# A change to a kernel

A Trainium2 kernel in Tile for eight cores. Each change is traced through the code before it is run; then its result is given, and at the end why.

## The inputs

From the reference program:

~~~python
kernel_name = 'mk_adj_preln_d2_adj_r2_7ee320'
~~~

The reference program's inputs, by name, type and shape, before any split over the cores:

~~~text
x: bfloat16 [8192, 128]
adj: bfloat16 [8192, 8192]
L0_gnn_W: bfloat16 [128, 128]
L0_gnn_b: bfloat16 [128]
L1_gnn_gcn_w: bfloat16 [128, 128]
L1_gnn_gcn_b: bfloat16 [128]
L1_gnn_ln_g: bfloat16 [128]
L1_gnn_ln_b: bfloat16 [128]
L1_gnn_w_in: bfloat16 [128, 512]
L1_gnn_conv_w: bfloat16 [256, 4]
L1_gnn_conv_b: bfloat16 [256]
L1_gnn_w_xp: bfloat16 [256, 40]
L1_gnn_w_dt: bfloat16 [8, 256]
L1_gnn_b_dt: bfloat16 [256]
L1_gnn_A_log: bfloat16 [256, 16]
L1_gnn_D_skip: bfloat16 [256]
L1_gnn_w_out: bfloat16 [256, 128]
~~~

## The kernel

This version passes the check below. Lines that stand in the diff are not repeated here, as marked.

~~~python
from collections import deque
import numpy as np
import concourse.bass as bass
import concourse.tile as tile
from concourse import mybir
from concourse.masks import make_identity
BF = mybir.dt.bfloat16
F32 = mybir.dt.float32
AF = mybir.ActivationFunctionType
ALU = mybir.AluOpType
PSUM = bass.MemoryType.PSUM
def input_shard_spec():
    return {}
def kernel(tc, ins, outs):
    nc = tc.nc
    V, S, G, T = nc.vector, nc.scalar, nc.gpsimd, nc.tensor
    x, adj, out = ins["x"], ins["adj"], outs[0]
    W0, b0 = ins["L0_gnn_W"], ins["L0_gnn_b"]
    gcn_w, gcn_b = ins["L1_gnn_gcn_w"], ins["L1_gnn_gcn_b"]
    ln_g, ln_b = ins["L1_gnn_ln_g"], ins["L1_gnn_ln_b"]
    w_in, conv_w, conv_b = ins["L1_gnn_w_in"], ins["L1_gnn_conv_w"], ins["L1_gnn_conv_b"]
    w_xp, w_dt, b_dt = ins["L1_gnn_w_xp"], ins["L1_gnn_w_dt"], ins["L1_gnn_b_dt"]
# ... lines 23 to 29 stand in the diff
    rv = [nc.dram_tensor(f"rv{b}", [4, 16, 8, 128], BF, kind="Internal") for b in range(8)]
    bcr = [nc.dram_tensor(f"bcr{b}", [32, 8, 128], BF, kind="Internal") for b in range(8)]
    oall = [nc.dram_tensor(f"oall{b}", [8, 128, 128], BF, kind="Internal") for b in range(8)]
    mask_c = nc.inline_tensor(np.array([[0.0]] + [[1.0]] * 7, np.float32))
    per = tc.alloc_tile_pool(name="per", bufs=1)
    big = tc.alloc_tile_pool(name="big", bufs=1)
    BB = 64 * 128 * 2
    adjT = [big.tile([128, 64, NB[w] * 128], BF, name=f"adjT{w}", offset=waves[w][0] * BB) for w in range(NW)]
    haloT = per.tile([128, 64, 24], BF, name="haloT")
    h2all = per.tile([128, 8, 1024], BF, name="h2all")
    x1 = per.tile([128, 8, 128], F32, name="x1")
    ident = per.tile([128, 128], BF, name="ident")
    identf = per.tile([128, 128], F32, name="identf")
    yr = [per.tile([128, 2, 128], BF, name=f"yr{b}") for b in range(8)]
    drecv = [y[0:8, :, :].rearrange("p h t -> p (h t)").bitcast(F32) for y in yr]
    epsc = per.tile([128, 2], F32, name="epsc")
    WT = per.tile([128, 128], BF, name="WT")
    gw = per.tile([128, 128], BF, name="gw")
    b0bc = per.tile([128, 128], BF, name="b0bc")
    Wk = per.tile([128, 4, 256], BF, name="Wk")
    wz = per.tile([128, 256], BF, name="wz")
    wxp = per.tile([128, 2, 40], BF, name="wxp")
    wbc = per.tile([128, 2, 32], BF, name="wbc")
    wdt = per.tile([8, 256], BF, name="wdt")
    wo = per.tile([128, 2, 128], BF, name="wo")
    vec = per.tile([128, 14], F32, name="vec")
    vb = per.tile([128, 9], BF, name="vb")
    Asc = per.tile([128, 4], F32, name="Asc")
    mask = per.tile([128, 1], F32, name="mask")
    selY = per.tile([128, 32], BF, name="selY")
    Cm = per.tile([128, 128], BF, name="Cm")
    J1 = per.tile([128, 128], BF, name="J1")
    dinv_own = per.tile([128, 8], F32, name="dinv_own")
    dinv = per.tile([128, 8, 8], F32, name="dinv")
    h3h = per.tile([128, 24], BF, name="h3h")
    SO = 7 * BB
    wnat = big.tile([128, 128], BF, name="wnat", offset=SO)
    wxc = big.tile([128, 256], BF, name="wxc", offset=SO + 256)
    cwb = big.tile([128, 1024], BF, name="cwb", offset=SO + 768)
    av = big.tile([128, 4], BF, name="av", offset=SO + 2816)
    ae = big.tile([128, 4], F32, name="ae", offset=SO + 2848)
    gb, gv, bv = vec[:, 0:1], vec[:, 1:2], vec[:, 2:3]
    cb, ncb, zb, nzb, bdt, Dk = vec[:, 3:5], vec[:, 5:7], vec[:, 7:9], vec[:, 9:11], vec[:, 11:13], vb[:, 5:7]
    hp = tc.alloc_tile_pool(name="hp", bufs=1)
    hall = hp.tile([128, 8, 1024], BF, name="hall")
    xo = hp.tile([128, 8, 128], BF, name="xo")
# ... lines 76 to 82 stand in the diff
        V.memset(epsc[:, 0:1], 1e-5)
        V.memset(epsc[:, 1:2], 1e-9)
        V.memset(J1[:], 1.0 / 128)
        def rstd(dst, src, eps):
            S.activation(dst, src, AF.Ln, bias=epsc[:, 0:1] if eps == 1e-5 else epsc[:, 1:2])
            S.activation(dst, dst, AF.Exp, scale=-0.5)
        lp = tc.alloc_tile_pool(name="ln0", bufs=1)
        xv = x[:, :].rearrange("(b c p) m -> c p b m", c=8, p=128)
        nc.sync.dma_start(out=xo[:], in_=xv[bass.ds(pid, 1)].rearrange("c p b m -> (c p) b m"))
        def layer0_norm():
            st = lp.tile([128, 8, 6], F32, name="st")
            mv = lp.tile([128, 8, 2], F32, name="mv")
            nb = lp.tile([128, 8], F32, name="nb")
            for b in range(8):
                V.bn_stats(out=st[:, b, :], in_=xo[:, b, :])
                V.bn_aggr(out=mv[:, b, :], in_=st[:, b, :])
            rstd(mv[:, :, 1], mv[:, :, 1], 1e-5)
            V.scalar_tensor_tensor(nb[:], mv[:, :, 0], -1.0, mv[:, :, 1], op0=ALU.mult, op1=ALU.mult)
            for b in range(8):
                S.activation(h0[:, b, :], xo[:, b, :], AF.Relu, bias=nb[:, b:b + 1], scale=mv[:, b, 1:2])
            inc = cc.remote_dma_broadcast_einops(hall[:], h0[:].rearrange("p b f -> p (b f)"),
# ... lines 104 to 110 stand in the diff
            q.dma_start(out=wxc[:], in_=w_in[:, 0:256])
            q.dma_start(out=wz[:], in_=w_in[:, 256:512])
            q.dma_start(out=gw[:], in_=gcn_w[:, :])
            q.dma_start(out=wxp[:], in_=w_xp[:, :].rearrange("(h p) c -> p h c", h=2))
# ... lines 115 to 121 stand in the diff
            q.dma_start(out=vb[:, 3:5], in_=conv_b[:].rearrange("(h p) -> p h", h=2))
            q.dma_start(out=vb[:, 5:7], in_=D_skip[:].rearrange("(h p) -> p h", h=2))
            q.dma_start(out=vb[:, 7:9], in_=b_dt[:].rearrange("(h p) -> p h", h=2))
# ... lines 125 to 133 stand in the diff
            cwv = cwb[:].rearrange("p (c k) -> p k c", k=4)
            for k in range(4):
                G.tensor_tensor(Wk[:, k, :], wxc[:], cwv[:, k, :], op=ALU.mult)
            for h in range(2):
                for w in range(2):
                    G.tensor_copy(wbc[:, h, :].rearrange("p (g w i) -> p w g i", g=4, w=2)[:, w, :, :],
                                  wxp[:, h, 8 + 16 * w:24 + 16 * w].rearrange("p (g i) -> p g i", g=4))
            G.tensor_tensor(Cm[:], ident[:], J1[:], op=ALU.subtract)
            idv = ident[:].rearrange("p (g d) -> p g d", g=4)
            G.tensor_add(selY[:], idv[:, 0, :], idv[:, 1, :])
            G.tensor_add(selY[:], selY[:], idv[:, 2, :])
            G.tensor_add(selY[:], selY[:], idv[:, 3, :])
            G.tensor_copy(vec[:, 0:3], vb[:, 0:3])
            G.tensor_copy(bdt, vb[:, 7:9])
            S.activation(ae[:], av[:], AF.Exp)
            G.tensor_scalar(Asc[:], ae[:], -1.0, 0.0, op0=ALU.mult, op1=ALU.add)
        def setup_bias(ps):
            lb = vb[:, 2:3]
            for h in range(2):
                for tap in range(4):
                    T.matmul(ps[:, h:h + 1], lhsT=Wk[:, tap, h * 128:(h + 1) * 128], rhs=lb, start=(tap == 0), stop=(tap == 3))
            for h in range(2):
                T.matmul(ps[:, 2 + h:3 + h], lhsT=wz[:, h * 128:(h + 1) * 128], rhs=lb, start=True, stop=True)
            V.tensor_tensor(cb, ps[:, 0:2], vb[:, 3:5], op=ALU.add)
            V.tensor_copy(zb, ps[:, 2:4])
            V.tensor_scalar(ncb, cb, -1.0, 0.0, op0=ALU.mult, op1=ALU.add)
            V.tensor_scalar(nzb, zb, -1.0, 0.0, op0=ALU.mult, op1=ALU.add)
        adv = adj[:, :].rearrange("(b c p) m -> c b p m", c=8, p=128)
        adh = adj[:, :].rearrange("(a q) m -> a q m", q=128)
        acc0 = tc.alloc_tile_pool(name="acc0", bufs=1, space=PSUM)
        a0 = acc0.tile([128, 8, 128], F32, name="a0")
        npool = tc.alloc_tile_pool(name="nat", bufs=5)
        sm = tc.alloc_tile_pool(name="sm", bufs=2)
        tps = tc.alloc_tile_pool(name="tp", bufs=2, space=PSUM)
        dps = tc.alloc_tile_pool(name="dps", bufs=2, space=PSUM)
        def hblk(c, b):
            return hall[:, c, b * 128:(b + 1) * 128]
        def arhs(q, b):
            w, j = wof[b]
            return adjT[w][:, q, j * 128:(j + 1) * 128]
        started = set()
        def mm0(s, ib):
            for c in range(8):
                bank = ib // 4
                first = bank not in started
                started.add(bank)
                T.matmul(a0[:, ib, :], lhsT=hblk(c, s), rhs=arhs(s * 8 + c, ib),
                         start=first, stop=(s == 7 and c == 7), skip_group_check=True)
        pend = deque()
        def drain(n):
            while pend and n > 0:
                mm0(*pend.popleft())
                n -= 1
        dps_t = {}
        dsums = {}
# ... lines 189 to 202 stand in the diff
            acc = dsums[b][:, kc:kc + 1]
            jk = x1[:].rearrange("p b f -> p (b f)").bitcast(BF)
            if kc == 3:
                V.tensor_scalar(jk[:, 0:512], nt[:, 0:512], 1.0, 0.0, op0=ALU.mult, op1=ALU.add, accum_out=dsums[b][:, 3:4])
                d2 = sm.tile([128, 1], F32, name="dp2")
                dsums[b, 2] = d2
# ... lines 209 to 230 stand in the diff
            dsend = sm.tile([1, 128], F32, name="dsend")
            V.tensor_copy(dsend[:], dr[0:1, 0:128])
            inc = cc.remote_dma_broadcast_einops(drecv[b], dsend[:], remote_sem=sems[1 + b],
                                                 repeat="R p c -> S (R p) c")
            cc.wait_inc(sems[1 + b], inc, acquire=[drecv[b]])
        def recv_d(b):
            dr = dps_t[b]
            T.transpose(dr[:, 128:136], drecv[b], identf[0:8, 0:8])
            V.tensor_copy(dinv[:, b, :], dr[:, 128:136])
            for c in range(8):
                V.tensor_scalar(hblk(c, b), hblk(c, b), dinv[:, b, c:c + 1], 0.0, op0=ALU.mult, op1=ALU.add)
            if b == 7:
                return
            for s in range(b + 1):
# ... lines 245 to 311 stand in the diff
                sl = slice(p * 256, p * 256 + 256)
# ... lines 313 to 377 stand in the diff
                for j in range(nb_):
# ... lines 379 to 393 stand in the diff
                                       op0=ALU.add, op1=ALU.mult)
            dbc = ps.tile([128, 2, 256], F32, name="dbc", tag="D")
            for h in range(2):
                T.matmul(dbc[0:8, 0, 0:n], lhsT=wxp[:, h, 0:8], rhs=u[:, h, 0:nb_, :], start=(h == 0), stop=(h == 1))
            for h in range(2):
                T.matmul(dbc[0:32, 1, 0:n], lhsT=wbc[:, h, :], rhs=u[:, h, 0:nb_, :], start=(h == 0), stop=(h == 1))
# ... lines 400 to 521 stand in the diff
    per.release()
~~~

## The check

Each version is built for the chip and then run in the instruction-level simulator with its race detector on. The run must end, and the outputs must be finite and agree with the reference within bounds. A version can fail by a data race, a semaphore race, a deadlock, NaN or inf, wrong values, a read of memory that it has not written, or a refusal by the build. The simulator fills memory that was never written with NaN and refuses most reads of bytes that still belong to an earlier tile. Tile gives a tile its slot at its first write; tiles of one tag take their slots in the order in which the code first writes them, while other ready work may be reordered; a deadlock over slots is found when the kernel is built.

## Change 1, to the kernel above

~~~diff
--- before.py
+++ after.py
@@ -23,7 +23,7 @@
     A_log, D_skip, w_out = ins["L1_gnn_A_log"], ins["L1_gnn_D_skip"], ins["L1_gnn_w_out"]
     S.preload_act_table_set("natural_log_exp_and_others")
     pid = nc.sync.partition_id()
-    waves = [[0], [1, 2], [3, 4], [5, 6], [7]]
+    waves = [[0], [1], [2, 3], [4, 5], [6, 7]]
     NW = len(waves)
     wof = {b: (w, j) for w, bl in enumerate(waves) for j, b in enumerate(bl)}
     NB = [len(bl) for bl in waves]
@@ -76,7 +76,7 @@
     h0 = hp.tile([128, 8, 128], BF, name="h0")
     shared = [hall[:], h2all[:]] + [y[:] for y in yr]
     shared += [t[:, :, :, :] for t in rv] + [t[:, :, :] for t in bcr] + [t[:, :, :] for t in oall]
-    with tc.collective(replica_groups=[list(range(8))], shared_outs=shared, sems=13 + 4 * 8) as cc:
+    with tc.collective(replica_groups=[list(range(8))], shared_outs=shared, sems=13 + 4 * 8) as cc, tc.manual_schedule():
         sems = list(cc.sems)
         make_identity(nc, ident[:])
         make_identity(nc, identf[:])
@@ -104,7 +104,7 @@
                                                  remote_sem=sems[0], repeat="R p c -> S p R c")
             cc.wait_inc(sems[0], inc, acquire=[hall[:]])
         def load_weights():
-            q = nc.sync
+            q = nc.gpsimd
             q.dma_start(out=wnat[:], in_=W0[:, :])
             q.dma_start(out=b0bc[:], in_=b0[:].unsqueeze(0).to_broadcast([128, 128]))
             q.dma_start(out=cwb[:], in_=conv_w[:, :].rearrange("c k -> (c k)").unsqueeze(0).to_broadcast([128, 1024]))
@@ -115,7 +115,7 @@
             q.dma_start(out=wdt[:], in_=w_dt[:, :])
             q.dma_start(out=wo[:], in_=w_out[:, :].rearrange("(h p) c -> p h c", h=2))
         def load_vecs():
-            q = nc.sync
+            q = nc.gpsimd
             q.dma_start(out=vb[:, 0:1], in_=gcn_b[:].unsqueeze(1))
             q.dma_start(out=vb[:, 1:2], in_=ln_g[:].unsqueeze(1))
             q.dma_start(out=vb[:, 2:3], in_=ln_b[:].unsqueeze(1))
@@ -125,9 +125,9 @@
             Av = A_log[:, :].rearrange("(h s p) (g i) -> s h g p i", h=2, s=8, g=4)
             for g in range(4):
                 for h in range(2):
-                    q.dma_start(out=av[g * 32 + h * 16:g * 32 + h * 16 + 16, :],
+                    nc.sync.dma_start(out=av[g * 32 + h * 16:g * 32 + h * 16 + 16, :],
                                 in_=Av[bass.ds(pid, 1), h, g, :, :].rearrange("s p i -> (s p) i"))
-            q.dma_start(out=mask[:], in_=mask_c[bass.ds(pid, 1), :].to_broadcast([128, 1]))
+            nc.sync.dma_start(out=mask[:], in_=mask_c[bass.ds(pid, 1), :].to_broadcast([128, 1]))
         def setup_compute(ps):
             T.transpose(ps[:, 0:64].bitcast(BF), wnat[:], ident[:])
             V.tensor_copy(WT[:], ps[:, 0:64].bitcast(BF))
@@ -189,14 +189,14 @@
         def load(b, kc):
             nt = npool.tile([128, 2048], BF, name="nt")
             cs = slice(kc * 2048, kc * 2048 + 2048)
-            if b < 8:
-                nc.sync.dma_start(out=nt[:], in_=adv[bass.ds(pid, 1), b, :, cs].rearrange("a p m -> (a p) m"))
-            else:
-                nc.sync.dma_start(out=nt[0:3, :], in_=adh[bass.ds((pid + 63) % 64, 1), 125:128, cs].rearrange("a p m -> (a p) m"))
-                for bb in range(1, 8):
-                    nc.sync.dma_start(out=nt[3 * bb:3 * bb + 3, :],
-                                      in_=adh[bass.ds(pid + 8 * bb - 1, 1), 125:128, cs].rearrange("a p m -> (a p) m"))
+            nc.sync.dma_start(out=nt[:], in_=adv[bass.ds(pid, 1), b, :, cs].rearrange("a p m -> (a p) m"))
             return nt
+        hnat = big.tile([24, 8192], BF, name="hnat", offset=6 * BB)
+        def load_halo():
+            nc.sync.dma_start(out=hnat[0:3, :], in_=adh[bass.ds((pid + 63) % 64, 1), 125:128, :].rearrange("a p m -> (a p) m"))
+            for bb in range(1, 8):
+                nc.sync.dma_start(out=hnat[3 * bb:3 * bb + 3, :],
+                                  in_=adh[bass.ds(pid + 8 * bb - 1, 1), 125:128, :].rearrange("a p m -> (a p) m"))
         def degree(b, kc, nt):
             if kc == 0:
                 dsums[b] = sm.tile([128, 4], F32, name="dp")
@@ -209,22 +209,28 @@
                 S.activation(jk[:, 512:2048], nt[:, 512:2048], AF.Copy, accum_out=d2[:])
             else:
                 S.activation(jk, nt[:], AF.Copy, accum_out=acc)
+        pts = {}
         def transp(b, kc, nt):
+            pt = tps.tile([128, 16, 128], BF, name="pt")
+            pts[b, kc] = pt
             rows = 128 if b < 8 else 24
-            pt = tps.tile([128, 16, 128], BF, name="pt")
             for c in range(16):
-                T.transpose(pt[:, c, 0:rows], nt[0:rows, c * 128:(c + 1) * 128], ident[0:rows, 0:rows])
+                o = c * 128 + (kc * 2048 if b == 8 else 0)
+                T.transpose(pt[:, c, 0:rows], nt[0:rows, o:o + 128], ident[0:rows, 0:rows])
+        def evac(b, kc):
+            pt = pts.pop((b, kc))
             qs = slice(kc * 16, kc * 16 + 16)
             if b < 8:
                 w, j = wof[b]
                 V.tensor_copy(adjT[w][:, qs, j * 128:(j + 1) * 128], pt[:])
             else:
                 V.tensor_copy(haloT[:, qs, :], pt[:, :, 0:24])
-        def send_d(b):
+        def sum_d(b):
             dsum = sm.tile([128, 1], F32, name="dsum")
             V.tensor_reduce(out=dsum[:], in_=dsums[b][:], op=ALU.add, axis=mybir.AxisListType.X)
             V.tensor_tensor(dsum[:], dsum[:], dsums[b, 2][:], op=ALU.add)
             rstd(dinv_own[:, b:b + 1], dsum[:], 1e-9)
+        def send_d(b):
             dr = dps.tile([128, 136], F32, name="dr")
             dps_t[b] = dr
             T.matmul(dr[0:1, 0:128], lhsT=dinv_own[:, b:b + 1], rhs=identf[:], start=True, stop=True)
@@ -245,67 +251,70 @@
                 pend.append((s, b))
             for ib in range(b):
                 pend.append((b, ib))
-        seq = [(b, kc) for b in (0, 8, 1, 2, 3, 4, 5, 6, 7) for kc in range(4)]
         nts = {}
-        li = 0
-        def load_next():
-            nonlocal li
-            if li < len(seq):
-                if seq[li][0] == 8:
-                    for kc in range(4):
-                        nts[seq[li]] = load(*seq[li])
-                        li += 1
-                        break
-                else:
-                    nts[seq[li]] = load(*seq[li])
-                    li += 1
-        for _ in range(4):
-            load_next()
+        order = [(b, kc) for b in range(8) for kc in range(4)]
+        nload = 0
+        def load_upto(n):
+            nonlocal nload
+            while nload < min(n, 32):
+                nts[order[nload]] = load(*order[nload])
+                nload += 1
         layer0_norm()
+        load_upto(4)
+        load_halo()
         load_weights()
-        for (b, kc) in seq:
-            while (b, kc) not in nts:
-                load_next()
+        for t, (b, kc) in enumerate(order):
+            load_upto(t + 1)
             nt = nts.pop((b, kc))
+            if kc == 0 and b > 0:
+                sum_d(b - 1)
+            degree(b, kc, nt)
             transp(b, kc, nt)
-            if b < 8:
-                degree(b, kc, nt)
-            if b == 1 and kc == 0:
+            if kc == 0 and b > 0:
+                send_d(b - 1)
+            evac(b, kc)
+            load_upto(t + 5)
+            if t == 3:
                 load_vecs()
-            prev = {1: 0}.get(b, b - 1) if 1 <= b < 8 else None
-            if b == 2 and kc == 0:
+                for k2 in range(4):
+                    transp(8, k2, hnat)
+                    evac(8, k2)
+            if b == 2 and kc == 3:
                 setup_compute(dps.tile([128, 136], F32, name="dr"))
-            if b == 3 and kc == 0:
+            if b == 3 and kc == 3:
                 setup_bias(dps.tile([128, 136], F32, name="dr"))
-            if prev is not None:
-                if kc == 0:
-                    send_d(prev)
-                if kc == 2:
-                    recv_d(prev)
-            drain((len(pend) + 3) // 4 if kc >= 2 else (len(pend) + 1) // 2)
+            if kc == 2 and b > 0:
+                recv_d(b - 1)
+            left = {0: 2, 1: 1, 2: 4, 3: 3}[kc]
+            drain((len(pend) + left - 1) // left)
+        sum_d(7)
+        while len(pend) > 4:
+            drain(1)
         send_d(7)
         drain(100)
         for s in range(7):
             mm0(s, 7)
         recv_d(7)
-        tps_done = tps
-        ep = sm
         st = lp.tile([128, 8, 6], F32, name="st1")
         mv = lp.tile([128, 8, 2], F32, name="mv1")
         nb = lp.tile([128, 8], F32, name="nb1")
         h2 = h0
-        def epi(b):
-            s0 = ep.tile([128, 128], BF, name="s0")
-            S.activation(s0[:], a0[:, b, :], AF.Copy)
+        s0s = {}
+        def epi_a(b):
+            s0s[b] = sm.tile([128, 128], BF, name="s0")
+            S.activation(s0s[b][:], a0[:, b, :], AF.Copy)
+        def epi_b(b):
             po = dps.tile([128, 136], F32, name="dr")
-            T.matmul(po[:, 0:128], lhsT=s0[:], rhs=WT[:], start=True, stop=True)
-            tmp = ep.tile([128, 128], F32, name="tmp")
+            T.matmul(po[:, 0:128], lhsT=s0s[b][:], rhs=WT[:], start=True, stop=True)
+            tmp = sm.tile([128, 128], F32, name="tmp")
             V.scalar_tensor_tensor(tmp[:], po[:, 0:128], dinv_own[:, b:b + 1], b0bc[:], op0=ALU.mult, op1=ALU.add)
             V.scalar_tensor_tensor(x1[:, b, :], tmp[:], 0.0, xo[:, b, :], op0=ALU.max, op1=ALU.add)
             V.bn_stats(out=st[:, b, :], in_=x1[:, b, :])
             V.bn_aggr(out=mv[:, b, :], in_=st[:, b, :])
+        def epi_c(b):
             rstd(mv[:, b, 1:2], mv[:, b, 1:2], 1e-5)
             V.scalar_tensor_tensor(nb[:, b:b + 1], mv[:, b, 0:1], -1.0, mv[:, b, 1:2], op0=ALU.mult, op1=ALU.mult)
+        def epi_d(b):
             S.activation(h2[:, b, :], x1[:, b, :], AF.Relu, bias=nb[:, b:b + 1], scale=mv[:, b, 1:2])
             if b % 2 == 1:
                 p = b // 2
@@ -313,65 +322,68 @@
                 inc = cc.remote_dma_broadcast_einops(h2all[:, :, sl], h2[:, b - 1:b + 1, :].rearrange("p b f -> p (b f)"),
                                                      remote_sem=sems[9 + p], repeat="R p c -> S p R c")
                 cc.wait_inc(sems[9 + p], inc, acquire=[h2all[:, :, sl]])
-        for ib in range(8):
-            mm0(7, ib)
-            if ib >= 1:
-                epi(ib - 1)
-        epi(7)
+        for t in range(11):
+            if t < 8:
+                mm0(7, t)
+                epi_a(t)
+            if 0 <= t - 1 < 8:
+                epi_b(t - 1)
+            if 0 <= t - 2 < 8:
+                epi_c(t - 2)
+            if 0 <= t - 3 < 8:
+                epi_d(t - 3)
         for pool in (dps, tps, sm, npool, acc0, lp, hp):
             pool.release()
         fr = tc.alloc_tile_pool(name="fr", bufs=1)
         keep = tc.alloc_tile_pool(name="keep", bufs=1)
         sc = tc.alloc_tile_pool(name="sc", bufs=2)
         ps = tc.alloc_tile_pool(name="ps1", bufs=1, space=PSUM)
-        def norm_front(a1ap, n, out_h3):
-            s1 = fr.tile([128, 256], BF, name="s1")
-            S.activation(s1[:, 0:n], a1ap, AF.Copy)
-            hps = ps.tile([128, 256], F32, name="hps", tag="H", bufs=2)
-            T.matmul(hps[:, 0:n], lhsT=gw[:], rhs=s1[:, 0:n], start=True, stop=True)
-            hr = fr.tile([128, 256], BF, name="hr")
-            S.activation(hr[:, 0:n], hps[:, 0:n], AF.Relu, bias=gb)
-            yield
-            cen = ps.tile([128, 256], F32, name="cen", tag="H", bufs=2)
-            T.matmul(cen[:, 0:n], lhsT=Cm[:], rhs=hr[:, 0:n], start=True, stop=True)
-            sq = fr.tile([128, 256], BF, name="sq")
-            S.activation(sq[:, 0:n], cen[:, 0:n], AF.Square)
-            var = ps.tile([128, 256], F32, name="var", tag="H", bufs=2)
-            T.matmul(var[:, 0:n], lhsT=J1[:], rhs=sq[:, 0:n], start=True, stop=True)
-            rs = fr.tile([128, 256], F32, name="rs")
-            rstd(rs[:, 0:n], var[:, 0:n], 1e-5)
-            yield
-            V.scalar_tensor_tensor(out_h3, cen[:, 0:n], gv, rs[:, 0:n], op0=ALU.mult, op1=ALU.mult)
-        def halo_front():
-            a1 = ps.tile([128, 2, 128], F32, name="a1")
+        uD, sz = {}, {}
+        def front(w):
+            bl, nb_ = waves[w], NB[w]
+            n = nb_ * 128
+            m = n + 24 if w == 0 else n
+            a1 = ps.tile([128, 256], F32, name="a1")
             for q in range(64):
                 b, c = q // 8, q % 8
-                T.matmul(a1[:, 0, 0:24], lhsT=h2all[:, c, b * 128:(b + 1) * 128], rhs=haloT[:, q, :],
+                T.matmul(a1[:, 0:n], lhsT=h2all[:, c, b * 128:(b + 1) * 128], rhs=adjT[w][:, q, :],
                          start=(q == 0), stop=(q == 63))
-            hf = fr.tile([128, 24], F32, name="hf")
-            for _ in norm_front(a1[:, 0, 0:24], 24, hf[:]):
-                pass
-            V.tensor_scalar(hf[:, 0:3], hf[:, 0:3], bv, mask[:, 0:1], op0=ALU.add, op1=ALU.mult)
-            V.tensor_scalar(hf[:, 0:3], hf[:, 0:3], bv, 0.0, op0=ALU.subtract, op1=ALU.add)
-            V.tensor_copy(h3h[:], hf[:])
-        uD, sz, us = {}, {}, {}
-        def front(w):
-            nb_ = NB[w]
-            n = nb_ * 128
-            a1 = ps.tile([128, 2, 128], F32, name="a1")
-            a1f = a1[:].rearrange("p b t -> p (b t)")
-            for q in range(64):
-                b, c = q // 8, q % 8
-                T.matmul(a1f[:, 0:n], lhsT=h2all[:, c, b * 128:(b + 1) * 128], rhs=adjT[w][:, q, :],
-                         start=(q == 0), stop=(q == 63))
-                if q % 32 == 31:
+                if q == 31:
                     yield
+            if w == 0:
+                a1h = ps.tile([128, 256], F32, name="a1h", tag="H", bufs=2)
+                for q in range(64):
+                    b, c = q // 8, q % 8
+                    T.matmul(a1h[:, 0:24], lhsT=h2all[:, c, b * 128:(b + 1) * 128], rhs=haloT[:, q, :],
+                             start=(q == 0), stop=(q == 63))
+            yield
+            s1 = fr.tile([128, 256], BF, name="s1")
+            S.activation(s1[:, 0:n], a1[:, 0:n], AF.Copy)
+            if w == 0:
+                S.activation(s1[:, n:m], a1h[:, 0:24], AF.Copy)
+            hps = ps.tile([128, 256], F32, name="hps", tag="H", bufs=2)
+            T.matmul(hps[:, 0:m], lhsT=gw[:], rhs=s1[:, 0:m], start=True, stop=True)
+            hr = fr.tile([128, 256], BF, name="hr")
+            S.activation(hr[:, 0:m], hps[:, 0:m], AF.Relu, bias=gb)
+            cen = ps.tile([128, 256], F32, name="cen", tag="H", bufs=2)
+            T.matmul(cen[:, 0:m], lhsT=Cm[:], rhs=hr[:, 0:m], start=True, stop=True)
+            sq = fr.tile([128, 256], BF, name="sq")
+            S.activation(sq[:, 0:m], cen[:, 0:m], AF.Square)
+            var = ps.tile([128, 256], F32, name="var", tag="H", bufs=2)
+            T.matmul(var[:, 0:m], lhsT=J1[:], rhs=sq[:, 0:m], start=True, stop=True)
+            rs = fr.tile([128, 256], F32, name="rs")
+            rstd(rs[:, 0:m], var[:, 0:m], 1e-5)
+            yield
             h3 = fr.tile([128, 2, 131], BF, name="h3")
-            for j, b in enumerate(waves[w]):
-                G.tensor_copy(h3[:, j, 0:3], h3h[:, b * 3:b * 3 + 3])
-            gen = norm_front(a1f[:, 0:n], n, h3[:, 0:nb_, 3:131])
-            for _ in gen:
-                yield
+            if w == 0:
+                hf = fr.tile([128, 24], F32, name="hf")
+                V.scalar_tensor_tensor(hf[:], cen[:, n:m], gv, rs[:, n:m], op0=ALU.mult, op1=ALU.mult)
+                V.tensor_scalar(hf[:, 0:3], hf[:, 0:3], bv, mask[:, 0:1], op0=ALU.add, op1=ALU.mult)
+                V.tensor_scalar(hf[:, 0:3], hf[:, 0:3], bv, 0.0, op0=ALU.subtract, op1=ALU.add)
+                V.tensor_copy(h3h[:], hf[:])
+            V.scalar_tensor_tensor(h3[:, 0:nb_, 3:131], cen[:, 0:n].rearrange("p (j t) -> p j t", t=128), gv,
+                                   rs[:, 0:n].rearrange("p (j t) -> p j t", t=128), op0=ALU.mult, op1=ALU.mult)
+            V.tensor_copy(h3[:, 0:nb_, 0:3], h3h[:, bl[0] * 3:bl[0] * 3 + nb_ * 3].rearrange("p (j r) -> p j r", r=3))
             xc = ps.tile([128, 2, 2, 128], F32, name="xc")
             zp = ps.tile([128, 2, 2, 128], F32, name="zp")
             for h in range(2):
@@ -379,15 +391,15 @@
                     for tap in range(4):
                         T.matmul(xc[:, h, j, :], lhsT=Wk[:, tap, h * 128:(h + 1) * 128], rhs=h3[:, j, tap:tap + 128],
                                  start=(tap == 0), stop=(tap == 3))
-            for h in range(2):
-                T.matmul(zp[:, h, 0:nb_, :], lhsT=wz[:, h * 128:(h + 1) * 128], rhs=h3[:, 0:nb_, 3:131], start=True, stop=True)
             e1 = fr.tile([128, 2, 2, 128], F32, name="e1")
             e1v = e1[:, :, 0:nb_, :]
             for h in range(2):
                 S.activation(e1[:, h, 0:nb_, :], xc[:, h, 0:nb_, :], AF.Exp, scale=-1.0, bias=ncb[:, h:h + 1])
-            yield
             S.activation(e1v, e1v, AF.Ln, bias=1.0)
             S.activation(e1v, e1v, AF.Exp, scale=-1.0)
+            for h in range(2):
+                T.matmul(zp[:, h, 0:nb_, :], lhsT=wz[:, h * 128:(h + 1) * 128], rhs=h3[:, 0:nb_, 3:131], start=True, stop=True)
+            yield
             u = fr.tile([128, 2, 2, 128], BF, name="u")
             for h in range(2):
                 V.scalar_tensor_tensor(u[:, h, 0:nb_, :], xc[:, h, 0:nb_, :], cb[:, h:h + 1], e1[:, h, 0:nb_, :],
@@ -400,122 +412,151 @@
             dtr = fr.tile([8, 256], BF, name="dtr")
             S.activation(dtr[:, 0:n], dbc[0:8, 0, 0:n], AF.Copy)
             bcs = fr.tile([32, 2, 128], BF, name="bcs")
-            V.tensor_copy(bcs[:, 0:nb_, :], dbc[0:32, 1, 0:n].rearrange("p (j t) -> p j t", t=128))
-            for j, b in enumerate(waves[w]):
+            S.activation(bcs[:, 0:nb_, :], dbc[0:32, 1, 0:n].rearrange("p (j t) -> p j t", t=128), AF.Copy)
+            for j, b in enumerate(bl):
                 sm_ = sems[14 + 4 * b]
                 inc = cc.remote_dma_broadcast_einops(bcr[b][:, :, :], bcs[:, j, :], remote_sem=sm_, repeat="R p t -> S p R t")
                 cc.wait_inc(sm_, inc, acquire=[bcr[b][:, :, :]])
-            yield
             dtp = ps.tile([128, 2, 256], F32, name="dtp", tag="D")
             for h in range(2):
                 T.matmul(dtp[:, h, 0:n], lhsT=wdt[:, h * 128:(h + 1) * 128], rhs=dtr[:, 0:n], start=True, stop=True)
             ab = fr.tile([128, 2, 256], F32, name="ab")
-            rl = fr.tile([128, 2, 256], F32, name="rl")
+            rl = fr.tile([128, 2, 256], F32, name="rl", tag="e1")
             for h in range(2):
                 S.activation(ab[:, h, 0:n], dtp[:, h, 0:n], AF.Abs, bias=bdt[:, h:h + 1])
             S.activation(ab[:, :, 0:n], ab[:, :, 0:n], AF.Exp, scale=-1.0)
-            for h in range(2):
-                V.tensor_scalar(rl[:, h, 0:n], dtp[:, h, 0:n], bdt[:, h:h + 1], 0.0, op0=ALU.add, op1=ALU.max)
             S.activation(ab[:, :, 0:n], ab[:, :, 0:n], AF.Ln, bias=1.0)
             yield
+            for h in range(2):
+                V.tensor_scalar(rl[:, h, 0:n], dtp[:, h, 0:n], bdt[:, h:h + 1], 0.0, op0=ALU.add, op1=ALU.max)
             dtw = fr.tile([128, 4, 2, 128], BF, name="dtw")
             V.tensor_tensor(dtw[:, 0:2, 0:nb_, :], ab[:, :, 0:n].rearrange("p h (j t) -> p h j t", t=128),
                             rl[:, :, 0:n].rearrange("p h (j t) -> p h j t", t=128), op=ALU.add)
             V.tensor_tensor(dtw[:, 2:4, 0:nb_, :], dtw[:, 0:2, 0:nb_, :], u[:, :, 0:nb_, :], op=ALU.mult)
-            for j, b in enumerate(waves[w]):
+            for j, b in enumerate(bl):
                 sm_ = sems[13 + 4 * b]
                 inc = cc.remote_dma_broadcast_einops(rv[b][:, :, :, :], dtw[:, :, j, :], remote_sem=sm_,
                                                      rearrange="R (S p) q t -> S q p R t", sizes=dict(p=16))
                 cc.wait_inc(sm_, inc, acquire=[rv[b][:, :, :, :]])
+            e2 = fr.tile([128, 2, 2, 128], F32, name="e2", tag="e1")
+            e2v = e2[:, :, 0:nb_, :]
+            for h in range(2):
+                S.activation(e2[:, h, 0:nb_, :], zp[:, h, 0:nb_, :], AF.Exp, scale=-1.0, bias=nzb[:, h:h + 1])
+            S.activation(e2v, e2v, AF.Ln, bias=1.0)
+            S.activation(e2v, e2v, AF.Exp, scale=-1.0)
             yield
             uD[w] = keep.tile([128, 2, nb_, 128], BF, name=f"uD{w}")
             sz[w] = keep.tile([128, 2, nb_, 128], BF, name=f"sz{w}")
             for h in range(2):
-                G.tensor_tensor(uD[w][:, h, :, :], u[:, h, 0:nb_, :], Dk[:, h:h + 1].unsqueeze(2).to_broadcast([128, nb_, 128]), op=ALU.mult)
-            e2 = fr.tile([128, 2, 2, 128], F32, name="e2", tag="e1")
-            e2v = e2[:, :, 0:nb_, :]
-            for h in range(2):
-                S.activation(e2[:, h, 0:nb_, :], zp[:, h, 0:nb_, :], AF.Exp, scale=-1.0, bias=nzb[:, h:h + 1])
-            S.activation(e2v, e2v, AF.Ln, bias=1.0)
-            S.activation(e2v, e2v, AF.Exp, scale=-1.0)
-            for h in range(2):
                 V.scalar_tensor_tensor(sz[w][:, h, :, :], zp[:, h, 0:nb_, :], zb[:, h:h + 1], e2[:, h, 0:nb_, :],
                                        op0=ALU.add, op1=ALU.mult)
-        hprev = [None] * 4
-        def scan(w):
-            nb_ = NB[w]
-            for j, b in enumerate(waves[w]):
-                rvv = rv[b][:, :, :, :].rearrange("(x h) p r t -> (h p) x (r t)", x=2)
-                bcv = bcr[b][:, :, :].rearrange("(g w i) r t -> g w i (r t)", w=2, g=4)
+            for h in range(2):
+                G.tensor_tensor(uD[w][:, h, :, :], u[:, h, 0:nb_, :], Dk[:, h:h + 1].unsqueeze(2).to_broadcast([128, nb_, 128]), op=ALU.mult)
+            yield
+        hst = {}
+        blk = {}
+        def scan_load(b):
+            rvv = rv[b][:, :, :, :].rearrange("(x h) p r t -> (h p) x (r t)", x=2)
+            bcv = bcr[b][:, :, :].rearrange("(g w i) r t -> g w i (r t)", w=2, g=4)
+            dwt = sc.tile([128, 2, 1024], BF, name="dwt")
+            BC = big.tile([128, 2, 4, 1024], BF, name=f"BC{b}", offset=(b % 2) * 2 * BB)
+            for wq in range(2):
+                for g in range(4):
+                    nc.sync.dma_start(out=BC[g * 32:g * 32 + 32, wq, :, :],
+                                      in_=bcv[g, wq].unsqueeze(0).to_broadcast([32, 4, 1024]))
+                if wq == 0:
+                    for g in range(4):
+                        nc.sync.dma_start(out=dwt[g * 32:g * 32 + 32, :, :], in_=rvv)
+            blk[b] = (dwt, BC)
+        ats, hcs, bbs = {}, {}, {}
+        def step_exp(n):
+            b, i = n // 4, n % 4
+            ats[n] = big.tile([128, 1024], F32, name=f"a{n}", offset=BB + (n % 2) * 4096)
+            S.activation(ats[n][:], blk[b][0][:, 0, :], AF.Exp, scale=Asc[:, i:i + 1])
+        def on_pool(n):
+            return n % 5 in (1, 3)
+        def step_bb(n, eng):
+            b, i = n // 4, n % 4
+            bbs[n] = sc.tile([128, 1024], BF, name="bb")
+            eng.tensor_tensor(bbs[n][:], blk[b][0][:, 1, :], blk[b][1][:, 0, i, :], op=ALU.mult)
+        def step_scan(n):
+            b, i = n // 4, n % 4
+            if n not in bbs:
+                step_bb(n, V)
+            if b % 2 == 0:
+                h_ = sc.tile([128, 1024], BF, name=f"h{i}", bufs=1)
+            else:
+                h_ = big.tile([128, 1024], BF, name=f"hb{n}", offset=BB + 8192 + i * 2048)
+            init = 0.0 if b == 0 else hst[n - 4][:, 1023:1024]
+            V.tensor_tensor_scan(h_[:], ats[n][:], bbs[n][:], init, op0=ALU.mult, op1=ALU.add)
+            hst[n] = h_
+            hcs[n] = sc.tile([128, 1024], BF, name="hc")
+            G.tensor_tensor(hcs[n][:], h_[:], blk[b][1][:, 1, i, :], op=ALU.mult)
+        yps = {}
+        def step_y(n):
+            b, i = n // 4, n % 4
+            if i == 0:
+                yps[b] = ps.tile([32, 2, 512], F32, name="yp")
+            yp = yps[b]
+            for q in range(2):
+                T.matmul(yp[:, q, :], lhsT=selY[:], rhs=hcs[n][:, q * 512:(q + 1) * 512], start=(i == 0), stop=(i == 3))
+            if i == 3:
                 ysb = sc.tile([32, 8, 128], BF, name="ysb", bufs=1)
-                dwt = sc.tile([128, 2, 1024], BF, name="dwt")
-                dtt, wt = dwt[:, 0, :], dwt[:, 1, :]
-                BC = big.tile([128, 2, 4, 1024], BF, name=f"BC{b}", offset=(b % 2) * BB)
-                for g in range(4):
-                    nc.sync.dma_start(out=dwt[g * 32:g * 32 + 32, :, :], in_=rvv)
-                for wq in range(2):
-                    for g in range(4):
-                        nc.sync.dma_start(out=BC[g * 32:g * 32 + 32, wq, :, :],
-                                          in_=bcv[g, wq].unsqueeze(0).to_broadcast([32, 4, 1024]))
-                yp = ps.tile([32, 2, 512], F32, name="yp")
-                for i in range(4):
-                    a = big.tile([128, 1024], F32, name=f"a{b}_{i}", offset=2 * BB + (i % 2) * 4096)
-                    S.activation(a[:], dtt, AF.Exp, scale=Asc[:, i:i + 1])
-                    bb = sc.tile([128, 1024], BF, name="bb", bufs=1)
-                    V.tensor_tensor(bb[:], wt, BC[:, 0, i, :], op=ALU.mult)
-                    if b % 2 == 0:
-                        h_ = sc.tile([128, 1024], BF, name=f"h{i}", bufs=1)
-                    else:
-                        h_ = big.tile([128, 1024], BF, name=f"hb{b}_{i}", offset=2 * BB + 8192 + i * 2048)
-                    init = 0.0 if hprev[i] is None else hprev[i][:, 1023:1024]
-                    V.tensor_tensor_scan(h_[:], a[:], bb[:], init, op0=ALU.mult, op1=ALU.add)
-                    hprev[i] = h_
-                    hc = sc.tile([128, 1024], BF, name="hc")
-                    G.tensor_tensor(hc[:], h_[:], BC[:, 1, i, :], op=ALU.mult)
-                    for q in range(2):
-                        T.matmul(yp[:, q, :], lhsT=selY[:], rhs=hc[:, q * 512:(q + 1) * 512],
-                                 start=(i == 0), stop=(i == 3))
-                    if i == 3:
-                        S.activation(ysb[:].rearrange("p r t -> p (r t)"),
-                                     yp[:].rearrange("p q t -> p (q t)"), AF.Copy)
-                        sm_ = sems[15 + 4 * b]
-                        inc = cc.remote_dma_broadcast_einops(yr[b][:], ysb[:], remote_sem=sm_,
-                                                             rearrange="R (h p) S t -> S (R p) h t", sizes=dict(h=2))
-                        cc.wait_inc(sm_, inc, acquire=[yr[b][:]])
-                    yield
-        def tail(w):
-            nb_ = NB[w]
-            for j, b in enumerate(waves[w]):
-                gt = fr.tile([128, 2, 128], BF, name="gt")
-                V.tensor_tensor(gt[:], yr[b][:], uD[w][:, :, j, :], op=ALU.add)
-                V.tensor_tensor(gt[:], gt[:], sz[w][:, :, j, :], op=ALU.mult)
-                op_ = ps.tile([128, 128], F32, name="op", tag="D")
-                for h in range(2):
-                    T.matmul(op_[:], lhsT=gt[:, h, :], rhs=wo[:, h, :], start=(h == 0), stop=(h == 1))
-                ob = fr.tile([128, 128], BF, name="ob")
-                V.tensor_tensor(ob[:], op_[:], x1[:, b, :], op=ALU.add)
-                sm_ = sems[16 + 4 * b]
-                inc = cc.remote_dma_broadcast_einops(oall[b][:, :, :], ob[:], remote_sem=sm_, repeat="R p f -> S R p f")
-                cc.wait_inc(sm_, inc, acquire=[oall[b][:, :, :]])
-                nc.sync.dma_start(out=out[b * 1024:(b + 1) * 1024, :].rearrange("(p r) f -> p (r f)", p=128),
-                                  in_=oall[b][:, :, :].rearrange("r p c -> (r p c)").rearrange("(q z) -> q z", q=128))
-        def run(gen):
-            for _ in gen:
-                pass
-        halo_front()
-        run(front(0))
-        run(front(1))
-        for w in range(NW):
-            nxt = front(w + 2) if w + 2 < NW else None
-            for n, _ in enumerate(scan(w)):
-                if n == 1 and w >= 1:
-                    tail(w - 1)
-                if nxt is not None:
-                    for _ in range(2 if NB[w] == 1 else 1):
-                        next(nxt, None)
-            if nxt is not None:
-                run(nxt)
-        tail(NW - 1)
+                S.activation(ysb[:].rearrange("p r t -> p (r t)"), yp[:].rearrange("p q t -> p (q t)"), AF.Copy)
+                sm_ = sems[15 + 4 * b]
+                inc = cc.remote_dma_broadcast_einops(yr[b][:], ysb[:], remote_sem=sm_,
+                                                     rearrange="R (h p) S t -> S (R p) h t", sizes=dict(h=2))
+                cc.wait_inc(sm_, inc, acquire=[yr[b][:]])
+        def tail(b):
+            w, j = wof[b]
+            gt = fr.tile([128, 2, 128], BF, name="gt")
+            V.tensor_tensor(gt[:], yr[b][:], uD[w][:, :, j, :], op=ALU.add)
+            V.tensor_tensor(gt[:], gt[:], sz[w][:, :, j, :], op=ALU.mult)
+            op_ = ps.tile([128, 128], F32, name="op", tag="H", bufs=2)
+            for h in range(2):
+                T.matmul(op_[:], lhsT=gt[:, h, :], rhs=wo[:, h, :], start=(h == 0), stop=(h == 1))
+            ob = fr.tile([128, 128], BF, name="ob")
+            V.tensor_tensor(ob[:], op_[:], x1[:, b, :], op=ALU.add)
+            sm_ = sems[16 + 4 * b]
+            inc = cc.remote_dma_broadcast_einops(oall[b][:, :, :], ob[:], remote_sem=sm_, repeat="R p f -> S R p f")
+            cc.wait_inc(sm_, inc, acquire=[oall[b][:, :, :]])
+        def store(b):
+            nc.sync.dma_start(out=out[b * 1024:(b + 1) * 1024, :].rearrange("(p r) f -> p (r f)", p=128),
+                              in_=oall[b][:, :, :].rearrange("r p c -> (r p c)").rearrange("(q z) -> q z", q=128))
+        fronts = [front(w) for w in range(NW)]
+        def stages(*ws):
+            for w in ws:
+                next(fronts[w], None)
+        stages(0, 0, 0, 0, 0)
+        stages(1)
+        stages(0)
+        stages(1)
+        stages(0, 1)
+        scan_load(0)
+        stages(2, 1)
+        todo = deque([(2, 1), (1,), (1, 2), (2,), (2,), (2,), (2,)] + [(3,)] * 7 + [(4,)] * 7)
+        step_exp(0)
+        for n in range(32):
+            b, i = n // 4, n % 4
+            if i == 1 and b + 1 < 8:
+                scan_load(b + 1)
+            if i == 1 and b >= 2:
+                store(b - 2)
+            step_scan(n)
+            if n + 1 < 32:
+                step_exp(n + 1)
+                if on_pool(n + 1):
+                    step_bb(n + 1, G)
+            if n >= 1:
+                step_y(n - 1)
+            if todo:
+                stages(*todo.popleft())
+            if i == 3 and b >= 1:
+                tail(b - 1)
+        step_y(31)
+        store(6)
+        tail(7)
+        store(7)
         for pool in (ps, sc, keep, fr):
             pool.release()
     big.release()
~~~

### Trace

1. The hunks, in order.
 - `waves` becomes [[0],[1],[2,3],[4,5],[6,7]]. This moves the offsets of `adjT{w}`, and `wof` and `NB` with them.
 - `tc.manual_schedule()` is entered, so code order is schedule order.
 - Weight and vector DMAs move to `nc.gpsimd`; the `pid` ones stay on `nc.sync`.
 - The halo is loaded once into `hnat` (`big`, 6*BB).
 - `transp` and `evac` are split, as are `sum_d` and `send_d`. The load loop is new, with `load_upto`.
 - The epilogue becomes `epi_a` to `epi_d`.
 - `front` is rewritten: halo inside wave 0, `a1h` in tag H, `rl` in tag e1, yields moved.
 - `scan` and `tail` become `scan_load`, `step_exp`, `step_bb`, `step_scan`, `step_y`, `tail` and `store`. BC moves to (b%2)*2*BB, and the a and hb tiles to BB.
 - The driver becomes `stages`, `todo` and a loop of 32.

2. Do the `big` offsets collide while live? BB = 16384 bytes. adjT0 is at 0, adjT1 at BB, adjT2 at 2BB to 4BB, adjT3 at 4BB to 6BB, adjT4 at 6BB to 8BB. `hnat` is 8192*2 = 16384 bytes, 6BB to 7BB; the staging weights start at 7BB. adjT4 is first written by `evac(6,0)` at t=24. `hnat` is last read at t=3, and wnat, wxc, cwb, av and ae at t=11 in `setup_compute`. No live overlap.

3. Are halo indices right? `o = c*128 + kc*2048` reaches 1920+6144 = 8064, and its slice ends at 8192. `ident[0:24,0:24]` matches 24 rows. All 24 rows of `hnat` are written, 3 by the first DMA and 21 by the loop. Closed by `hnat[3*bb:3*bb+3, :]`.

4. Slots in phase one. nt has 5 slots: four loads, then `load_upto(t+5)` at t=0 takes the fifth, and at t=1 nt5 takes nt0's slot, whose readers precede it. `pt` is evacuated before two more are allocated. `dr` of `send_d(b-1)` at kc=0 is last read at kc=2, and the setup tiles come at kc=3, so two slots suffice. PSUM is 2 (a0) + 4 (pt) + 2 (dr) = 8 banks.

5. Does a0 accumulation survive? `recv_d(0)` queues (0,0) and `recv_d(1)` queues (0,1),(1,1),(1,0). `start=first` occurs once per bank (ib//4). The Trainium skill's PSUM page says later groups on disjoint columns find clear bits and overwrite. For block 7, `mm0(s,7)` covers s=0..6 and `mm0(7,t)` covers s=7. The sum is complete.

6. Epilogue: `s0` has two slots. `epi_a(t+1)` reuses s0[t-1], which `epi_b(t-1)` read in trip t. `epi_d` sends after odd b, four sends on sems 9 to 12. It closes.

7. PSUM in phase two: a1 1, H 2, xc 1, zp 1, D 1, yp 2, total 8 banks; `op_` now shares H. Wave 0 in H: a1h, hps, cen (after a1h was copied to s1), var. `cen` is read in the following call of the generator, with no H allocation between for wave 1. Waves 3 and 4 run calls 3 and 4 at n=9,10 and n=16,17, with `tail` only at i=3. No slot cycle.

8. Yields of `front`, by call:
 - call 1: q 0 to 31.
 - call 2: q 32 to 63, plus the halo matmuls for w=0.
 - call 3: norm through `rstd`.
 - call 4: h3, xc, e1, zp.
 - call 5: u, dbc, the `bcr[b]` send and wait, dtp, ab.
 - call 6: rl, dtw, the `rv[b]` send and wait, e2.
 - call 7: sz, uD.

 The shown lines between `u` and `dtr` hold no further yield. Each wave needs seven calls.

9. Driver counts before the loop. Front 0 gets five calls, then one, then one: all 7. Front 1 gets `stages(1)`, `stages(1)`, the 1 in `stages(0, 1)` and the 1 in `stages(2, 1)`: 4 calls. Front 2 gets 1. `scan_load(0)` comes after front 0's call 6, so rv0 and bcr0 have been received.

10. Loop trips. n=0 pops (2,1): front 2 call 2, front 1 call 5, which delivers bcr1. At n=1, near the top, `if i == 1 and b + 1 < 8: scan_load(b + 1)` runs `scan_load(1)`. Only at the bottom does `stages(*todo.popleft())` pop (1,), front 1's call 6. Is rv1 present at that read? The DMA is `nc.sync.dma_start(out=dwt[g * 32:g * 32 + 32, :, :], in_=rvv)` with `rvv` a view of `rv[1]`. The only writer is `cc.remote_dma_broadcast_einops(rv[b][:, :, :, :], dtw[:, :, j, :], ...)`, in call 6. Its `cc.wait_inc(sm_, inc, acquire=[rv[b][:, :, :, :]])` is there too. The read is therefore coded before the send and before the wait.

11. Could scheduling save it? Dependencies follow the order of tracing, so this read becomes an earlier access, not a reader of the later write; manual scheduling does not move it behind call 6. The BC half with wq=0 waits for bcr1, which arrived in call 5, and dwt has a second unused slot. Nothing on these lines makes the dwt read wait for rv1. `rv1` is an Internal DRAM tensor with no other writer, so its bytes are unwritten at that time: NaN.

12. Other blocks. `scan_load(2)` at n=5 has the same shape: front 2's calls 2 to 6 are at n=0,2,3,4,5, and call 6 is at the bottom of n=5. Block 3 at n=9 is fine. Block 4 is loaded at n=13 and front 3's call 6 is at n=12. Block 6 is loaded at n=21 and front 4's call 6 is at n=19. So blocks 1 and 2 are early.

13. Does BC1 overwrite live adjT2? Its offset is 2BB; front 2's last adjT2 matmul is call 2, n=0, before n=1. The a tiles at BB follow front 1's call 2. `a(n+1)` reuses a(n-1) after its scan. hb of b=3 follows b=2's init reads. `hc` and `bb` rotate over two slots with their readers already past. These close.

14. Would a race be met first? Peers also write rv1 into this core, and whether that write is ordered behind this core's early read depends on the collective helper's ready signalling, which the printed lines do not show. On time, the read follows bcr1, while every peer's rv1 send still needs the rl and dtw work. So the unwritten read comes first; a race report is a possible companion. After the read, `step_exp(4)` takes the exponential of dwt, so NaN would travel on if the read is not stopped.

15. Weighing: the certain fault is `scan_load(1)` reading `rv[1]` one stage before it is filled, with `scan_load(2)` repeating it. Memory placement, slots and banks otherwise hold. The forecast is a failure by a read of never-written memory; a race, or NaN further on, are the other forms that the same fault could take.

Verdict before the run: it reads memory that it has not written, or goes out of bounds (chance of passing: 4 in 100).

### Result

The version produced NaN or inf.

~~~text
concourse.bass_interp.WorkerFailure: Worker process crashed during simulation: 1 (exit code 1), 5 (exit code 1), 6 (exit code 1), 7 (exit code 1), 8 (exit code 1)
Worker 1 raised bass_rust.NonfiniteError: rv1 has 65536 nan elements, 100%
(The other workers' errors are in this exception's `raised`, and on stderr.)
~~~

## Trying a fix

Step 10 names this fault and step 12 its repeat at block 2. The message's `rv1` with 65536 NaN elements, 100%, is all of the 4 x 16 x 8 x 128 tensor, read by `scan_load(1)` before front 1's call 6. Each load must follow its wave's call 6.

~~~diff
--- before.py
+++ after.py
@@ -539,5 +539,5 @@
         for n in range(32):
             b, i = n // 4, n % 4
-            if i == 1 and b + 1 < 8:
+            if i == 2 and b + 1 < 8:
                 scan_load(b + 1)
             if i == 1 and b >= 2:
~~~

Loads for blocks 1 to 7 move to n=2, 6, 10, 14, 18, 22, 26. Call 6 of fronts 1 to 4 ends at n=1, 5, 12, 19, so every load follows its announced receive. The first use, `step_exp(4b + 4)`, stays one trip later, and slots and `todo` are unchanged. `store(b - 2)` now precedes the load on the sync queue, but its `tail` is coded earlier. A race hidden by the crash is the remaining risk. Chance of passing: 85 in 100.

The patched version passed the check.

The run confirms the later load on all eight cores; the patched version was not run on a chip. The patch cures the fault: `scan_load(b + 1)` at `i == 2` follows call 6 of its wave for every block from 1 to 7. It gives up one trip of lead for each of these loads, blocks 3 to 7 included, which were not early. Bringing call 6 of fronts 1 and 2 forward in `todo` is another place, which no run tested.

## Why change 1 failed

The rule that decides the case comes from the collective helper: `cc.wait_inc` executes nothing by default and holds no engine. Of this core's reads and writes of the buffer in `acquire=`, only the later ones wait for the count, and later means in the order of the code.

Before the change the drivers kept that order. `run(front(0))` and `run(front(1))` stood before the loop, and `run(nxt)` finished the front of wave `w + 2` before the scan of that wave.

On a chip the run would be harmed too: block 1 would be computed from bytes that were not yet sent.

The trace in hindsight. Steps 9 to 11 decided it, and they hold: the count of front 1's calls, then the place of `scan_load(1)` before the sixth. Step 12's counts for blocks 2 to 6 hold too, and the patched version removes the repeat at block 2 with the same line. Step 14 foresaw NaN from this read. Steps 9 to 11 say too much in one point: `rv0`, `bcr0` and `bcr1` have not arrived once the call is traced. Their receives are only announced there, and the later loads wait for the counts, so the conclusion stands. The class in the verdict differs: it named a read of unwritten memory, and the check reported the same fault as NaN found in `rv1`. The race that step 14 left open did not show in the patched version.

To carry over. When a software pipeline's stage generator is advanced by a `todo` list, count the calls up to each trip and check that the load of a received buffer is traced after the call that sends it and declares its wait.
